# A change to a kernel

A Trainium2 kernel in raw Bass. Each change is traced through the code before it is run; then its result is given, and at the end why.

## The inputs

The reference program's inputs, by name, type and shape:

~~~text
x: float32 [16, 512, 128]
adj: float32 [512, 512]
L0_gnn_Wg0: float32 [128, 128]
L0_gnn_bg0: float32 [128]
L0_gnn_Wg1: float32 [128, 128]
L0_gnn_bg1: float32 [128]
L0_gnn_Wih: float32 [4, 512, 128]
L0_gnn_Whh: float32 [4, 512, 128]
L0_gnn_bih: float32 [4, 512]
L0_gnn_bhh: float32 [4, 512]
L1_gnn_alpha_train: float32 [512]
L1_gnn_w: float32 [128, 128]
L1_gnn_d: float32 [128]
L1_gnn_fc_in_w: float32 [128, 128]
L1_gnn_fc_in_b: float32 [128]
L2_gnn_W1: float32 [128, 128]
L2_gnn_b1: float32 [128]
L2_gnn_W2: float32 [128, 128]
L2_gnn_b2: float32 [128]
L3_gnn_W_lin: float32 [128, 128]
L3_gnn_W_val: float32 [128, 128]
L3_gnn_a: float32 [4, 32]
L3_gnn_W_out: float32 [128, 128]
L3_gnn_src: int32 [256]
L3_gnn_dst: int32 [256]
~~~

## The kernel

This version passes the check below. Parts that the changes do not touch are left out, as marked.

~~~python
from contextlib import ExitStack
import concourse.bass as bass
from concourse import mybir
F32 = mybir.dt.float32
I32 = mybir.dt.int32
ALU = mybir.AluOpType
ACT = mybir.ActivationFunctionType
AX = mybir.AxisListType
ds = bass.ds
P = 128
N = 512
C = N // P
B = 16
D = 128
TINY = 1e-30
HOUSE = N - 2
class Link:
    def __init__(self, eng, sem, lag=0):
        self.eng, self.sem, self.lag, self.n = eng, sem, lag, 0
# ... lines 20 to 24 left out
    def start(self, ins):
        self.n += 1
        ins.then_inc(self.sem, 1)
    def wait(self, back=0):
# ... lines 29 to 40 left out
def take(eng, sem, n=1):
# ... lines 42 to 48 left out
    def sem(name):
        return ctx.enter_context(nc.semaphore(name))
    return sb, ps, sem
def laplacian(nc, k, adj, x):
    with ExitStack() as ctx:
        sb, ps, sem = allocators(nc, ctx)
# ... lines 55 to 67 left out
        pool_link = sem("lap_pool_link")
        block = ctx.enter_context(nc.Block())
        @block.sync
        def _(sp):
            sp.dma_start(k.adj[:], adj.rearrange("(c p) m -> p c m", p=P)).then_inc(adj_loaded, 16)
            for c in range(C):
                sp.dma_start(k.x[:, c], x[:, c * P:(c + 1) * P, :].rearrange("b p d -> p b d")).then_inc(k.x_loaded, 16)
        @block.gpsimd
        def _(pool):
            link = Link(pool, pool_link)
            link(pool.memset(k.ones[:], 1.0))
            pool.affine_select(out=k.ident[:], in_=k.ones[:], compare_op=ALU.is_equal, fill=0.0, base=0,
                               pattern=[[-1, P]], channel_multiplier=1).then_inc(consts, 1)
            pool.iota(k.iota[:], pattern=[[1, N]], base=0, channel_multiplier=0,
                      allow_small_or_imprecise_dtypes=True).then_inc(consts, 1)
            pool.iota(k.node[:], pattern=[[P, C]], base=0, channel_multiplier=1,
                      allow_small_or_imprecise_dtypes=True).then_inc(consts, 1)
        @block.tensor
        def _(pe):
            pe.wait_ge(adj_loaded, 16)
            pe.wait_ge(consts, 3)
            for c in range(C):
                if c >= 2:
                    pe.wait_ge(turn_used, c - 1)
                for r in range(C):
                    last = pe.transpose(turned[:, c % 2, r * P:(r + 1) * P],
                                        k.adj[:, r, c * P:(c + 1) * P], k.ident[:])
                last.then_inc(turn_ready, 1)
            pe.wait_ge(diag_ready, C)
            for c in range(C):
                last = pe.matmul(dinv_row[:, c * P:(c + 1) * P], k.ones[:], dsel[:, c, :], start=True, stop=True)
            last.then_inc(row_ready, 1)
        @block.scalar
        def _(act):
            act.wait_ge(deg_ready, 1)
            act.activation(sums[:, 5, :], sums[:, 4, :], ACT.Sqrt).then_inc(root_ready, 1)
        @block.vector
        def _(dve):
            link = Link(dve, dve_link)
# ... lines 107 to 119 left out
            link(dve.tensor_tensor(deg, deg, diag, ALU.subtract))
            link(dve.tensor_scalar(good, deg, 0.0, None, ALU.is_gt))
            link(dve.tensor_tensor(deg, deg, good, ALU.mult))
            link(dve.tensor_tensor(deg, deg, good, ALU.subtract))
# ... lines 124 to 140 left out
            for c in range(C):
                here = k.neg[:, c, c * P:(c + 1) * P]
                link(dve.scalar_tensor_tensor(out=here, in0=k.ident[:], scalar=tmp[:, c:c + 1], in1=here,
                                              op0=ALU.mult, op1=ALU.add))
NB = 32
DELTA = 2.0 ** -50
def tridiagonal(nc, k):
    with ExitStack() as ctx:
        sb, ps, sem = allocators(nc, ctx)
        BF16 = mybir.dt.bfloat16
        PARTS = 3
# ... lines 152 to 154 left out
        below = sb("below", [P, C, N])
        first = sb("first", [P, C, N])
        vwv = sb("vwv", [P, C, NB + 3, 4])
        x_parts = sb("x_parts", [P, C, PARTS], BF16)
        x_rest = sb("x_rest", [P, C])
# ... lines 160 to 165 left out
        corr_ae = sb("corr_ae", [P, 2, C])
        v_y_ae = sb("v_y_ae", [P, 2, C, PARTS + 1])
        y = sb("y", [P, C])
        inv_mask = sb("inv_mask", [P, C])
        vt_half = sb("vt_half", [P, C])
        v = sb("v", [P, C])
        x_scaled = sb("x_scaled", [P, C])
        y_scaled = sb("y_scaled", [P, C])
        side = sb("side", [P, C])
# ... lines 175 to 177 left out
        tiny = sb("tiny", [P, 1])
        off_panel = sb("off_panel", [P, NB])
# ... lines 180 to 187 left out
        set_up = sem("set_up")
        dve_did = sem("tri_dve_did")
        opened = sem("panel_opened")
        norm_ready = sem("norm_ready2")
        coef_ready = sem("coef_ready")
        row_ready = sem("row_ready2")
        product_ready = sem("product_ready")
        dot_ready = sem("dot_ready")
        root_ready = sem("root_ready2")
        e_ready = sem("e_ready")
        column_ready = sem("column_ready")
        vt_ready = sem("vt_ready")
        half_ready = sem("half_ready")
        turned_ready = sem("turned_ready")
        sides_ready = sem("sides_ready")
        change_ready = sem("change_ready")
# ... lines 204 to 209 stand in the diff
        panels = [(p, p * NB, min(NB, HOUSE - p * NB), p * NB // P) for p in range(N // NB)]
        pos = {}
        def window(c, start, steps):
# ... lines 213 to 228 stand in the diff
            def mark(ins, *name):
                did[0] += 1
                ins.then_inc(dve_did, 1)
                pos[name] = did[0]
            def after(*name):
                dve.wait_ge(dve_did, pos[name])
            def after_all():
                dve.wait_ge(dve_did, did[0])
            dve.wait_ge(set_up, 5)
            mark(dve.memset(vwv[:], 0.0), "clear")
            mark(dve.memset(v_y_ae[:], 0.0), "clear")
            mark(dve.tensor_scalar(A[:], k.neg[:], -1.0, None, ALU.mult), "A")
            after("clear")
            mark(dve.tensor_copy(vwv[:, :, 0, 2], first[:, :, 0]), "e", 0)
            after("A")
            mark(dve.tensor_tensor(y_scaled[:], A[:, :, 0], below[:, :, 0], ALU.mult), "x masked")
            after("x masked")
            mark(dve.scalar_tensor_tensor(out=vwv[:, :, 0, 1], in0=vwv[:, :, 0, 2], scalar=DELTA, in1=y_scaled[:],
                                          op0=ALU.mult, op1=ALU.add), "x", 0)
            mark(dve.scalar_tensor_tensor(out=x_parts[:, :, 0], in0=vwv[:, :, 0, 2], scalar=DELTA, in1=y_scaled[:],
                                          op0=ALU.mult, op1=ALU.add), "x0")
            after("x0")
            mark(dve.tensor_tensor(xx[:], vwv[:, :, 0, 1:3].rearrange("p c t -> p t c"),
                                   vwv[:, :, 0, 1].unsqueeze(1).broadcast_to([P, 2, C]), ALU.mult), "xx")
            mark(dve.tensor_tensor(x_rest[:], vwv[:, :, 0, 1], x_parts[:, :, 0], ALU.subtract), "x_rest")
            mark(dve.tensor_tensor(x_parts[:, :, 1], vwv[:, :, 0, 1], x_parts[:, :, 0], ALU.subtract), "x1")
            after("x1")
            mark(dve.tensor_tensor(x_parts[:, :, 2], x_rest[:], x_parts[:, :, 1], ALU.subtract), "x2", 0)
            mark(dve.tensor_reduce(xx_sum[:], xx[:], AX.X, ALU.add), "xx", 0)
            after_all()
            dve.sem_clear(dve_did)
            did[0] = 0
            dve.nop().then_inc(opened, 1)
            def split(p, c0):
# ... lines 263 to 265 left out
                n_casts = sum(2 * (C - pc0) for pp, _, _, pc0 in panels if pp < p and pc0 < C - 1)
                for i, r in enumerate(range(c0, C)):
                    dve.wait_ge(cast_ready, n_casts + i + 1)
                    mark(dve.tensor_tensor(rest[:, r, o:N], A[:, r, o:N], parts[:, 0, r, o:N], ALU.subtract), "rest", p, r)
                for i, r in enumerate(range(c0, C)):
                    dve.wait_ge(cast_ready, n_casts + (C - c0) + i + 1)
                    mark(dve.tensor_tensor(parts[:, 2, r, o:N], rest[:, r, o:N], parts[:, 1, r, o:N], ALU.subtract),
                         "split", p)
            def step(j, row, c0, last):
                n = C - c0
                here, there = j % 2, 1 - j % 2
                x, e = vwv[:, c0:C, here, 1], vwv[:, c0:C, here, 2]
                x_next, e_next = vwv[:, c0:C, there, 1], vwv[:, c0:C, there, 2]
                s, alpha = norm_of(n)[:, 0:1], norm_of(n)[:, 1:2]
                nb, h = off_panel[:, j:j + 1], tau_panel[:, j:j + 1]
                mask = below[:, c0:C, row + 1]
                corr, ae = corr_ae[:, 0, c0:C], corr_ae[:, 1, c0:C]
                w = vwv[:, c0:C, 2 + j, 1]
                def scaled(out, by):
                    return dve.tensor_tensor(out.rearrange("p c (j t) -> p c j t", t=2), vwv[:, c0:C, 2:2 + j, 0:2],
                                             by.rearrange("p (j t) -> p j t", t=2).unsqueeze(1).broadcast_to([P, n, j, 2]),
# ... lines 287 to 293 left out
                mark(dve.tensor_scalar(sgn, alpha, 0.0, 0.5, ALU.is_ge, ALU.subtract), "sgn")
# ... lines 295 to 297 left out
                after("q")
                mark(dve.scalar_tensor_tensor(out=q2, in0=q, scalar=s, in1=root[:], op0=ALU.mult, op1=ALU.add), "q2")
                if j:
                    after("prod_e")
                else:
                    dve.wait_ge(panel_kept, row // NB)
                mark(dve.tensor_reduce(ae, prod_e[:, c0:C, 0:1 + 2 * j], AX.X, ALU.add), "ae", row)
                after("q2")
                mark(dve.tensor_tensor(nb, q2, sgn, ALU.mult), "nb")
                after("nb")
                mark(dve.scalar_tensor_tensor(out=h, in0=nb, scalar=alpha, in1=s, op0=ALU.mult, op1=ALU.add), "h")
                mark(dve.scalar_tensor_tensor(out=v[:, c0:C], in0=e, scalar=nb, in1=x, op0=ALU.mult, op1=ALU.add), "v")
                dve.wait_ge(e_ready, row + 1)
                mark(dve.reciprocal(inv_nb, nb), "inv_nb")
                after("h")
                mark(dve.reciprocal(tau, h), "tau", row)
                if j:
                    dve.wait_ge(coef_ready, row - row // NB)
                    mark(scaled(prod[:, c0:C, 0:2 * j], coef[:, 0:2 * j]), "prod")
                    after("prod")
                    mark(dve.tensor_reduce(corr, prod[:, c0:C, 0:2 * j], AX.X, ALU.add), "corr")
                else:
                    mark(dve.memset(corr, 0.0), "corr")
                after("corr")
                if n > 1:
                    mark(dve.tensor_tensor(v_y_ae[:, :, c0:C, PARTS], corr_ae[:, :, c0:C],
                                           v[:, c0:C].unsqueeze(1).broadcast_to([P, 2, n]), ALU.mult), "v_corr_ae")
                    dve.wait_ge(product_ready, row + 1)
                    mark(dve.tensor_tensor(v_y_ae[:, 0, c0:C, 0:PARTS], product[:, c0:C, :],
                                           v[:, c0:C].unsqueeze(2).broadcast_to([P, n, PARTS]), ALU.mult), "v_y")
                    mark(dve.tensor_reduce(y[:, c0:C], product[:, c0:C, :], AX.X, ALU.add), "y_base")
                    after("v_y")
                    mark(dve.tensor_reduce(pp_sum[:], v_y_ae[:, :, c0:C, :].rearrange("p t c i -> p t (c i)"), AX.X, ALU.add),
                         "pp", row)
# ... lines 332 to 351 stand in the diff
                after("y_kept")
# ... lines 353 to 358 stand in the diff
                mark(dve.scalar_tensor_tensor(out=k2, in0=nb, scalar=v2, in1=v1, op0=ALU.mult, op1=ALU.add), "k2")
                if n >= 3:
# ... lines 361 to 382 stand in the diff
                    after("on_pairs")
                    mark(dve.tensor_reduce(on_pairs_sum[:, 0:2 * j + 2], on_pairs[:, c0:C, 0:2 * j + 2].rearrange("p c f -> p f c"),
                                           AX.X, ALU.add), "on_pairs", row + 1)
            changed = 0
            for p, base, steps, c0 in panels:
                o = c0 * P
                if p == 0:
                    split(0, 0)
                for j in range(steps):
                    step(j, base + j, c0, j == steps - 1)
# ... lines 393 to 398 stand in the diff
                dve.nop().then_inc(opened, 1)
                for r in range(c0, C):
                    changed += 1
                    dve.wait_ge(change_ready, changed)
                    mark(dve.tensor_tensor(A[:, r, o:N], A[:, r, o:N], change[:, r, o:N], ALU.add), "changed", p + 1, r)
                if p + 1 < len(panels):
                    split(p + 1, panels[p + 1][3])
            after_all()
            for c in range(C):
                mark(dve.tensor_tensor(first[:, c, 0:P], A[:, c, c * P:(c + 1) * P], k.ident[:], ALU.mult), "diag")
            after("diag")
            mark(dve.tensor_scalar(first[:, 0, P:2 * P], k.ident[:], A[:, C - 1, N - 2:N - 1], None, ALU.mult), "last")
            after("last")
            dve.nop().then_inc(set_up, 1)
            dve.wait_ge(set_up, 7)
            dve.wait_ge(panel_kept, len(panels))
# ... lines 415 to 420 stand in the diff
                n = C - c0
                if n >= 3:
                    pe.matmul(norm_of(n), k.ones[:], xx_sum[:], start=True, stop=True).then_inc(norm_ready, 1)
                    return
                for c in range(c0, C):
                    last = pe.matmul(norm_of(n), vwv[:, c, j % 2, 1:2].broadcast_to([P, P]), vwv[:, c, j % 2, 1:3],
                                     start=(c == c0), stop=(c == C - 1))
                last.then_inc(norm_ready, 1)
            def coefs(j, c0):
                if c0 == C - 1:
                    pe.matmul(coef[:, 0:2 * j].rearrange("p (j t) -> p j t", t=2), vwv[:, c0, j % 2, 1:2].broadcast_to([P, P]),
                              vwv[:, c0, 2:2 + j, 1:3], start=True, stop=True).then_inc(coef_ready, 1)
                else:
                    pe.matmul(coef[:, 0:2 * j], k.ones[:], on_pairs_sum[:, 0:2 * j], start=True, stop=True)\
                        .then_inc(coef_ready, 1)
            def row_of(row, j, c0):
                c = (row + 1) // P
                pe.matmul(row_e[:, 0:2 * j].rearrange("p (j t) -> p j t", t=2), vwv[:, c, j % 2, 2:3].broadcast_to([P, P]),
                          vwv[:, c, 2:2 + j, 1:3], start=True, stop=True).then_inc(row_ready, 1)
            def products(c0):
                if c0 == C - 1:
                    last = pe.matmul(product[:, c0, 0:1], A[:, c0, c0 * P:N], vwv[:, c0, x_slot, 1:2],
                                     start=True, stop=True)
                else:
                    for r in range(c0, C):
                        for c in range(c0, C):
                            for i in range(PARTS):
                                last = pe.matmul(product[:, r, 0:PARTS], parts[:, i, c, r * P:(r + 1) * P], x_parts[:, c, :],
# ... lines 449 to 451 left out
            pe.wait_ge(opened, 1)
            for p, base, steps, c0 in panels:
                n = C - c0
                for j in range(steps):
                    row = base + j
                    x_slot = j % 2
                    if row:
                        pe.wait_ge(e_ready, row)
                        pe.wait_ge(vt_ready, row)
                    if n <= 2:
                        if j:
                            pe.wait_ge(dve_did, pos["x", row])
                        norm(j, c0)
                    if j:
                        pe.wait_ge(dve_did, pos["w", row - 1])
                        row_of(row, j, c0)
                    if n >= 3:
                        if j:
                            pe.wait_ge(dve_did, pos["xx", row])
                        norm(j, c0)
                        if j:
                            pe.wait_ge(dve_did, pos["on_pairs", row])
# ... lines 474 to 481 stand in the diff
                            pe.wait_ge(dve_did, pos["on_pairs", row])
                        coefs(j, c0)
                    if n > 1:
                        pe.wait_ge(dve_did, pos["pp", row])
                        pe.matmul(totals[:, 0:2], k.ones[:], pp_sum[:], start=True, stop=True).then_inc(dot_ready, 1)
                    else:
                        pe.wait_ge(dve_did, pos["pp", row])
                        pe.matmul(totals[:, 0:2], v[:, c0:C].broadcast_to([P, P]), corr_ae[:, :, c0], start=True, stop=True)\
                            .then_inc(dot_ready, 1)
                o = c0 * P
                pe.wait_ge(vt_ready, base + steps)
                pe.wait_ge(dve_did, pos["w", base + steps - 1])
                for i in range(2):
                    for c in range(c0, C):
                        last = pe.transpose(change[0:4 * steps, i, c * P:(c + 1) * P], window(c, i, steps), k.ident[:])
                last.then_inc(turned_ready, 1)
                pe.wait_ge(sides_ready, 2 * (p + 1))
                for r in range(c0, C):
                    pe.matmul(change[:, r, o:N], vw_t[0:4 * steps, r * P:(r + 1) * P], wv_t[0:4 * steps, o:N],
                              start=True, stop=True).then_inc(change_ready, 1)
                pe.wait_ge(opened, p + 2)
            pe.wait_ge(set_up, 6)
            for c in range(C):
                pe.matmul(change[:, 0, c * P:(c + 1) * P], k.ones[:], first[:, c, 0:P], start=True, stop=True)
            pe.matmul(change[:, 1, 0:P], k.ones[:], first[:, 0, P:2 * P], start=True, stop=True).then_inc(set_up, 1)
        @block.scalar
        def _(act):
            def casts(p, c0, where):
# ... lines 510 to 512 left out
                for r in range(c0, C):
                    if p:
                        act.wait_ge(dve_did, pos["changed", p, r])
                    act.copy(parts[:, 0, r, o:N], A[:, r, o:N]).then_inc(cast_ready, 1)
                for r in range(c0, C):
                    act.wait_ge(dve_did, pos["rest", p, r])
                    act.copy(parts[:, 1, r, o:N], rest[:, r, o:N]).then_inc(cast_ready, 1)
            act.wait_ge(set_up, 5)
            act.wait_ge(opened, 1)
            for p, base, steps, c0 in panels:
                n = C - c0
                casts(p, c0, None)
                for j in range(steps):
                    row = base + j
                    if j == 0:
                        if n == 1:
                            act.wait_ge(dve_did, pos["changed", p, C - 1])
                        act.copy(prod_e[:, c0:C, 0], A[:, c0:C, row + 1]).then_inc(column_ready, 1)
                    act.wait_ge(norm_ready, row + 1)
                    act.activation(root[:], norm_of(n)[:, 0:1], ACT.Sqrt, bias=tiny[:]).then_inc(root_ready, 1)
                    act.copy(vwv[:, c0:C, 1 - j % 2, 2], first[:, c0:C, row + 1]).then_inc(e_ready, 1)
                    act.wait_ge(dve_did, pos["tau", row])
                    act.activation(vwv[:, c0:C, 2 + j, 0:3:2], v[:, c0:C].unsqueeze(2).broadcast_to([P, n, 2]), ACT.Copy,
                                   scale=tau).then_inc(vt_ready, 1)
                    act.wait_ge(vt_ready, row + 1)
                    act.activation(vt_half[:, c0:C], vwv[:, c0:C, 2 + j, 0], ACT.Copy, scale=0.5).then_inc(half_ready, 1)
                    if j + 1 < steps:
                        act.wait_ge(dve_did, pos["ae", row])
                        act.copy(prod_e[:, c0:C, 0], A[:, c0:C, row + 2]).then_inc(column_ready, 1)
                act.wait_ge(turned_ready, p + 1)
                act.copy(wv_t[0:4 * steps, c0 * P:N], change[0:4 * steps, 1, c0 * P:N]).then_inc(sides_ready, 1)
                act.activation(k.off[:, base:base + steps], off_panel[:, 0:steps], ACT.Copy, scale=-1.0)
                act.copy(k.tau[:, base:base + steps], tau_panel[:, 0:steps])
                act.copy(k.refl[:, c0:C, base:base + steps], vwv[:, c0:C, 2:2 + steps, 0])
                act.wait_ge(opened, p + 2)
                act.drain().then_inc(panel_kept, 1)
ROUNDS = 4
CUTS = 15
BLOCK = 8
SPLITS = (N // 32, N // 16, N // 8, N // 4, N // 2)
def eigenvalues(nc, k):
    L = C * CUTS
# ... lines 555 to 557 left out
    with ExitStack() as ctx:
        sb, ps, sem = allocators(nc, ctx)
# ... lines 560 to 564 left out
        steps = sb("steps", [P, CUTS])
# ... lines 566 to 578 left out
        whole = sb("whole", [P, 1])
# ... lines 580 to 597 left out
        set_up = sem("eig_set_up")
        dve_link = sem("eig_dve_link")
        block = ctx.enter_context(nc.Block())
        flat = cut[:].rearrange("p g j -> p (g j)")
        @block.scalar
        def _(act):
            act.nop().then_inc(poly_free, 2)
            with act.Fori(0, (1 + ROUNDS) * H // BLOCK // 2) as _:
                for b in range(2):
                    take(act, poly_full)
                    take(act, sign_free)
                    act.activation(sign[:, b], poly[:, b, :, 1:BLOCK + 2, :], ACT.Sign).then_inc(sign_full, 1)
                    act.drain().then_inc(poly_free, 1)
                    take(act, both_full)
                    take(act, agree_free)
                    act.activation(agree[:], both[:, :, 0:BLOCK * L], ACT.Abs).then_inc(agree_full, 1)
        @block.tensor
        def _(pe):
            pe.nop().then_inc(sign_free, 2)
            pe.nop().then_inc(agree_free, 1)
            pe.wait_ge(set_up, 2)
            def rows_of(b, way, s):
                return sign[:, b, way, s:s + BLOCK, :].rearrange("p s l -> p (s l)")
            def sweep():
                take(pe, total_clear)
                pe.matmul(total[:], identb[:], zero[:], start=True, stop=True, skip_group_check=True)
                with pe.Fori(0, H // BLOCK // 2) as _:
                    for b in range(2):
                        take(pe, sign_full)
                        for way in range(2):
                            here = both[:, way, 0:BLOCK * L]
                            pe.matmul(here, identb[:], rows_of(b, way, 0), start=True, stop=False)
                            last = pe.matmul(here, identb[:], rows_of(b, way, 1), start=False, stop=True)
# ... lines 631 to 648 left out
        def _(dve):
            link = Link(dve, dve_link)
            dve.memset(zero[:], 0.0).then_inc(set_up, 1)
            dve.tensor_copy(identb[:], k.ident[:]).then_inc(set_up, 1)
# ... lines 653 to 655 left out
            for way, src in ((0, k.off[:, 0:H - 1]), (1, k.off[:, H:N - 1][:, ::-1])):
# ... lines 657 to 659 left out
            link(magnitude(dve, k.work[:], k.off[:]))
# ... lines 661 to 663 left out
            link(dve.tensor_scalar(bound[:], bound[:], TINY, None, ALU.add))
# ... lines 665 to 671 left out
            link(dve.tensor_scalar(whole[:], k.node[:, 0:1], float(L), None, ALU.mult))
            link(dve.tensor_scalar(number[:], k.iota[:, 1:L + 1], whole[:], None, ALU.add))
# ... lines 674 to 677 left out
            pair = Link(dve, dve_link, lag=1)
            def sweep():
# ... lines 680 to 682 left out
                for i in range(H // BLOCK // 4):
                    for turn in range(4):
                        b = turn % 2
                        for s in range(BLOCK):
                            row = i * (4 * BLOCK) + (turn * BLOCK + s)
                            last = s == BLOCK - 1
                            for way in range(2):
                                pair(dve.scalar_tensor_tensor(out=term[:, way, :], in0=flat, scalar=rows[:, way, row:row + 1],
                                                              in1=poly[:, b, way, s + 1, :], op0=ALU.subtract, op1=ALU.mult))
# ... lines 692 to 694 left out
                            for way in range(2):
                                pair(dve.scalar_tensor_tensor(out=poly[:, b, way, s + 2, :], in0=poly[:, b, way, s, :],
                                                              scalar=off2[:, way, row:row + 1], in1=term[:, way, :],
                                                              op0=ALU.mult, op1=ALU.subtract))
                                if last and way == 0:
                                    pair(dve.tensor_tensor(size[:], size2[:, :, 0, :], size2[:, :, 1, :], ALU.max))
                                elif last:
# ... lines 702 to 706 left out
                        pair.now(dve.tensor_tensor(poly[:, 1 - b, :, 0:2, :], newest,
                                                   size[:].bitcast(F32).unsqueeze(2).broadcast_to([P, 2, 2, L]), ALU.mult))
                    pair.restart()
                p0, p1, r0, r1 = (poly[:, 0, way, s, :] for way in range(2) for s in range(2))
                e = k.off[:, H - 1:H]
# ... lines 712 to 715 left out
                link(dve.tensor_tensor(m[0], m[0], m[1], ALU.subtract))
# ... lines 717 to 720 left out
                link(dve.tensor_tensor(m[0], m[0], m[3], ALU.subtract))
# ... lines 722 to 738 left out
            with dve.Fori(0, ROUNDS) as _:
                link(dve.tensor_scalar(width[:], width[:], 1.0 / (CUTS + 1), None, ALU.mult))
                link(dve.tensor_scalar(steps[:], k.iota[:, 1:CUTS + 1], width[:], None, ALU.mult))
                link(dve.tensor_tensor(cut[:], steps[:].unsqueeze(1).broadcast_to([P, C, CUTS]),
                                       k.lam[:].unsqueeze(2).broadcast_to([P, C, CUTS]), ALU.add))
                link.restart()
                sweep()
                link(dve.tensor_tensor(fewer[:], count[:].rearrange("p (g j) -> p g j", g=C),
                                       need[:].unsqueeze(2).broadcast_to([P, C, CUTS]), ALU.is_ge))
# ... lines 748 to 754 left out
def diffusion_terms(nc, k):
    dt = 1.0 / STEPS
    from math import comb
    with ExitStack() as ctx:
        sb, ps, sem = allocators(nc, ctx)
# ... lines 760 to 771 left out
        block = ctx.enter_context(nc.Block())
        ready = [0]
        @block.vector
        def _(dve):
            link = Link(dve, dve_link)
            dve.wait_ge(sig, 1)
            link(dve.tensor_scalar(half[:], half[:], 0.5 * dt, None, ALU.mult))
            link(dve.tensor_tensor(S[:], k.adj_t[:], half[:].unsqueeze(1).broadcast_to([P, C, N]), ALU.mult))
            link(dve.tensor_scalar(keep[:], half[:], -1.0, 1.0 - dt, ALU.mult, ALU.add))
            for c in range(C):
                here = slice(c * P, (c + 1) * P)
                link(dve.tensor_tensor(keep[:, here], keep[:, here], k.ident[:], ALU.mult))
                link(dve.tensor_tensor(S[:, c, here], S[:, c, here], keep[:, here], ALU.add))
# ... lines 785 to 810 left out
        def _(act):
            act.activation(half[:], k.alpha[:], ACT.Sigmoid).then_inc(sig, 1)
        @block.tensor
        def _(pe):
            pe.wait_ge(dve_link, ready[1])
            pe.matmul(bank[:, 0, 0:D], k.sq_t[:, 0, :], scaled[:], start=True, stop=True).then_inc(pe_done, 1)
            for j in range(2, STEPS + 1):
                pe.wait_ge(dve_link, ready[j])
                pe.matmul(bank[:, j % 2, 0:D], W[:], power[:, j - 1, :], start=True, stop=True).then_inc(pe_done, 1)
            pe.wait_ge(dve_link, ready[STEPS + 2])
            for i in range(STEPS + 1):
                pe.matmul(bank[:, 2 + i // 4, (i % 4) * D:(i % 4 + 1) * D], k.w[:, 4, :], pi[:, i, :], start=True, stop=True)
                last = pe.matmul(bank[0:1, 5 + i // 4, (i % 4) * D:(i % 4 + 1) * D], k.cols[:, 33:34], pi[:, i, :],
                                 start=True, stop=True)
            last.then_inc(pe_done, 1)
def vectors_and_diffusion(nc, k):
    with ExitStack() as ctx:
        sb, ps, sem = allocators(nc, ctx)
# ... lines 829 to 840 left out
        gam, mask = k.adj, k.u
# ... lines 842 to 851 left out
        block = ctx.enter_context(nc.Block())
        @block.gpsimd
        def _(pool):
            pool.wait_ge(top_ready, 1)
            pool.partition_all_reduce(one[:, 1:2], one[:, 0:1], P, bass.bass_isa.ReduceOp.max).then_inc(tops_ready, 1)
# ... lines 857 to 885 left out
        def _(pe):
            for n, step in enumerate(ORDER):
                kind, i = step[0], step[1]
                here = bank[:, n % 8, :]
                first = max(n - 7, needed(step) + 1)
                if first > 0:
                    pe.wait_ge(free, first)
                if kind == "turn":
                    for c in range(C):
                        last = pe.transpose(here[:, c * P:(c + 1) * P], k.S[:, c, i * P:(i + 1) * P], k.ident[:])
                elif kind in ("square", "cube"):
                    right = k.S if kind == "square" else S2
                    for c in range(C):
                        last = pe.matmul(here, S_rows[:, c, i * P:(i + 1) * P], right[:, c, :], start=(c == 0),
                                         stop=(c == C - 1))
                elif kind in ("once", "twice"):
                    by = k.S if kind == "once" else S2
                    for c in range(C):
                        last = pe.matmul(here, k.x[:, c, i, :], by[:, c, :], start=(c == 0), stop=(c == C - 1))
                elif kind == "sum":
                    by = S2 if i else k.S
                    for c in range(C):
                        last = pe.matmul(here[0:1, :], k.ones[:, 0:1], by[:, c, :], start=(c == 0), stop=(c == C - 1))
                elif kind == "bias":
                    for nt in range(C):
                        there = here[:, nt * D:(nt + 1) * D]
                        for j in range(3):
                            left = sums[0:1, j - 1, nt * P:(nt + 1) * P] if j else k.ones[0:1, :]
                            last = pe.matmul(there, left, k.r[:, 3 * i + j, :], start=(j == 0), stop=(j == 2 and i == 2))
                        if i < 2:
                            for c in range(C):
                                last = pe.matmul(there, S3[:, c, nt * P:(nt + 1) * P], bias[:, (i + 1) % 2, c, :],
                                                 start=False, stop=(c == C - 1))
                else:
                    q, g, nt = step
                    def ahead(c):
                        return pe.matmul(here, S3[:, c, nt * P:(nt + 1) * P],
                                         held(q, g + 1, c).rearrange("p b d -> p (b d)"), start=(c == 0),
                                         stop=(c == C - 1 and g == 1))
                    if g < 2:
                        pe.wait_ge(free, max(first, place[q, g + 1, 0] + 1))
                        ahead(0)
                    for b in range(4):
                        for j in range(3):
                            last = pe.matmul(here[:, b * D:(b + 1) * D], turned(q * 4 + b, j)[:, nt * P:(nt + 1) * P],
# ... lines 931 to 940 left out
        def _(act):
            for n, step in enumerate(ORDER):
                kind, i = step[0], step[1]
                here = bank[:, n % 8, :]
# ... lines 945 to 954 left out
                elif kind == "sum":
                    to, here = sums[:, i, :], here[0:1, :]
                elif kind == "bias":
                    to = bias[:, i % 2, :, :].rearrange("p c d -> p (c d)")
                else:
                    q, g, nt = step
                    to, here = held(q, g, nt), here.rearrange("p (b d) -> p b d", d=D)
                act.copy(to, here).then_inc(free, 1)
        @block.vector
        def _(dve):
# ... lines 965 to 1025 left out
            tol, se, ae = one[:, 2:3], one[:, 3:4], one[:, 4:5]
# ... lines 1027 to 1074 left out
def back_transform(nc, k):
    LEVELS = 7
    with ExitStack() as ctx:
        sb, ps, sem = allocators(nc, ctx)
# ... lines 1079 to 1091 left out
        block = ctx.enter_context(nc.Block())
        @block.gpsimd
        def _(pool):
            pool.affine_select(out=upper[:], in_=k.ones[:], compare_op=ALU.is_gt, fill=0.0, base=0,
                               pattern=[[1, P]], channel_multiplier=-1).then_inc(consts, 1)
# ... lines 1097 to 1193 left out
def load(nc, k, ins):
    with ExitStack() as ctx:
        sb, ps, sem = allocators(nc, ctx)
# ... lines 1197 to 1204 left out
        pool_link = sem("load_pool_link")
        vec = sem("vectors_loaded")
        block = ctx.enter_context(nc.Block())
        @block.sync
        def _(sp):
            sp.wait_ge(k.x_loaded, 16 * C)
        @block.scalar
        def _(act):
            def get(to, name, view):
                act.dma_start(to, view(ins[name])).then_inc(loaded, 16)
            get(wih[:], "L0_gnn_Wih", lambda w: w.rearrange("s (g r) d -> r (s g) d", r=P))
            get(whh[:], "L0_gnn_Whh", lambda w: w.rearrange("s (g r) d -> r (s g) d", r=P))
            for i, name in enumerate(("L1_gnn_w", "L3_gnn_W_lin", "L3_gnn_W_val", "L3_gnn_W_out")):
                get(square[:, i, :], name, lambda w: w)
            for i, name in enumerate(("L0_gnn_Wg0", "L0_gnn_Wg1", "L2_gnn_W1", "L2_gnn_W2", "L1_gnn_fc_in_w")):
                get(k.w[:, i, :], name, lambda w: w)
            act.wait_ge(loaded, 16 * 11)
        @block.gpsimd
        def _(pool):
            pool.dma_start(stack[0:16, :], ins["L0_gnn_bih"].rearrange("s (g r) -> (s g) r", r=P)).then_inc(vec, 16)
            pool.dma_start(stack[16:32, :], ins["L0_gnn_bhh"].rearrange("s (g r) -> (s g) r", r=P)).then_inc(vec, 16)
            for i, name in enumerate(("L2_gnn_b1", "L1_gnn_fc_in_b", "L1_gnn_d")):
                pool.dma_start(stack[32 + i:33 + i, :], ins[name].rearrange("(o r) -> o r", o=1)).then_inc(vec, 16)
            pool.dma_start(stack[35:36, :], ins["L3_gnn_a"].rearrange("(o h) j -> o (h j)", o=1)).then_inc(vec, 16)
            for i, name in enumerate(("L0_gnn_bg0", "L0_gnn_bg1", "L2_gnn_b2")):
                pool.dma_start(k.rows[:, i, :], ins[name].rearrange("(o r) -> o r", o=1)).then_inc(vec, 16)
            pool.dma_start(k.alpha[:], ins["L1_gnn_alpha_train"].rearrange("(o n) -> o n", o=1)
                           .broadcast_to([P, N])).then_inc(vec, 16)
            for i, name in enumerate(("L3_gnn_src", "L3_gnn_dst")):
                pool.dma_start(k.edge_row[:, i, :], ins[name].rearrange("(o e) -> o e", o=1)
                               .broadcast_to([P, E])).then_inc(vec, 16)
            pool.wait_ge(vec, 16 * 12)
            pool.nop().then_inc(pool_link, 1)
        @block.tensor
        def _(pe):
            pe.wait_ge(loaded, 16 * 11)
            pe.wait_ge(pool_link, 1)
            for j, src in enumerate((wih, whh)):
                if j:
                    pe.wait_ge(used, 1)
                for s in range(4):
                    for g in range(4):
                        last = pe.transpose(area[:, s, g * P:(g + 1) * P], src[:, s * 4 + g, :], k.ident[:])
                last.then_inc(turned, 1)
            pe.wait_ge(used, 2)
            for i in range(4):
                pe.transpose(area[:, 0, i * P:(i + 1) * P], square[:, i, :], k.ident[:])
            pe.transpose(area[:, 1, 0:36], stack[0:36, :], k.ident[0:36, 0:36]).then_inc(turned, 1)
        @block.vector
        def _(dve):
            for j, to in enumerate((k.wih_t, k.whh_t)):
                dve.wait_ge(turned, j + 1)
                dve.tensor_copy(to[:], area[:].rearrange("p s (g r) -> p (s g) r", r=P)).then_inc(used, 1)
            dve.wait_ge(turned, 3)
            dve.tensor_copy(k.sq_t[:], area[:, 0, :].rearrange("p (i m) -> p i m", m=P)).then_inc(used, 1)
            dve.tensor_copy(k.cols[:], area[:, 1, 0:36]).then_inc(used, 1)
            dve.wait_ge(used, 4)
            dve.tensor_tensor(k.gate_bias[:], k.cols[:, 0:16], k.cols[:, 16:32], ALU.add).then_inc(used, 1)
            dve.wait_ge(used, 5)
def graph_conv(nc, k):
    with ExitStack() as ctx:
        sb, ps, sem = allocators(nc, ctx)
# ... lines 1267 to 1275 left out
        block = ctx.enter_context(nc.Block())
# ... lines 1277 to 1316 left out
        def _(dve):
            dve.wait_ge(ready[3], 1)
            dve.tensor_copy(bias[:], bank[3][:, 0, 0:D]).then_inc(bias_ready, 1)
            dve.tensor_copy(rowsum[:], bank[3][0:1, 1, :])
            dve.drain().then_inc(done[1], 1)
            dve.wait_ge(bias_ready, 1)
            for i in range(B + 2):
                if i < B:
                    dve.wait_ge(ready[0], i + 1)
                    if i >= 2:
                        dve.wait_ge(ready[1], i - 1)
                    dve.tensor_copy(spread[:, i % 2, :], bank[0][:, i % 2, :]).then_inc(done[0], 1)
                b = i - 2
                if 0 <= b:
                    dve.wait_ge(ready[2], b + 1)
                    if b >= 2:
                        dve.wait_ge(ready[3], b)
                    dve.tensor_tensor(mixed[:, b % 2, :, :], bank[2][:, b % 2, :].rearrange("p (c d) -> p c d", d=D),
                                      bias[:].unsqueeze(1).broadcast_to([P, C, D]), ALU.add).then_inc(done[2], 1)
        @block.scalar
        def _(act):
            for i in range(B + 3):
                b = i - 1
                if 0 <= b < B:
                    act.wait_ge(ready[1], b + 1)
                    if b >= 2:
                        act.wait_ge(ready[2], b - 1)
                    act.activation(hidden[:, b % 2, :], bank[1][:, b % 2, :], ACT.Relu).then_inc(done[1], 1)
                b = i - 3
                if 0 <= b < B:
                    act.wait_ge(ready[3], b + 2)
                    act.activation(k.h[:, b, :], bank[3][:, b % 2, :], ACT.Relu).then_inc(done[3], 1)
def lstms(nc, k):
    with ExitStack() as ctx:
        sb, ps, sem = allocators(nc, ctx)
# ... lines 1352 to 1364 left out
        block = ctx.enter_context(nc.Block())
# ... lines 1366 to 1447 left out
        _, ps, sem = allocators(nc, ctx)
# ... lines 1449 to 1451 left out
        block = ctx.enter_context(nc.Block())
        @block.tensor
        def _(pe):
            for b in range(B):
                if b >= 4:
                    pe.wait_ge(used, b - 3)
                for c in range(C):
                    last = pe.transpose(bank[:, b % 4, c * P:(c + 1) * P], k.h[:, b, c * P:(c + 1) * P], k.ident[:])
                last.then_inc(ready, 1)
        @block.vector
        def _(dve):
            for b in range(B):
                dve.wait_ge(ready, b + 1)
                xb = k.x[:, :, b, :]
                dve.tensor_tensor(xb, xb, bank[:, b % 4, :].rearrange("p (c d) -> p c d", d=D), ALU.add)\
                    .then_inc(used, 1)
def layer_norm(nc, k, tag, out=None):
    R = C * B
    with ExitStack() as ctx:
        sb, _, sem = allocators(nc, ctx)
# ... lines 1472 to 1481 left out
        block = ctx.enter_context(nc.Block())
        @block.scalar
        def _(act):
            for c in range(C):
                act.wait_ge(centred, c + 1)
                act.activation(sq[:, c], k.x[:, c], ACT.Square).then_inc(squared, 1)
            act.wait_ge(var_ready, 1)
            act.activation(root[:], var[:], ACT.Sqrt).then_inc(root_ready, 1)
        @block.vector
        def _(dve):
            link = Link(dve, dve_link)
            per = lambda t, c: t[:, c * B:(c + 1) * B]
            for c in range(C):
                link(dve.tensor_reduce(per(mean, c), k.x[:, c], AX.X, ALU.add))
                link(dve.tensor_scalar(per(mean, c), per(mean, c), 1.0 / D, None, ALU.mult))
                dve.tensor_tensor(k.x[:, c], k.x[:, c], per(mean, c).unsqueeze(2).broadcast_to([P, B, D]),
                                  ALU.subtract).then_inc(centred, 1)
            for c in range(C):
                dve.wait_ge(squared, c + 1)
                link(dve.tensor_reduce(per(var, c), sq[:, c], AX.X, ALU.add))
            dve.tensor_scalar(var[:], var[:], 1.0 / D, 1e-5, ALU.mult, ALU.add).then_inc(var_ready, 1)
            dve.wait_ge(root_ready, 1)
            link(dve.reciprocal(root[:], root[:]))
            for c in range(C):
                link(dve.tensor_tensor(k.x[:, c], k.x[:, c], per(root, c).unsqueeze(2).broadcast_to([P, B, D]),
                                       ALU.mult))
        @block.sync
        def _(sp):
            if out is not None:
                for c in range(C):
                    sp.wait_ge(dve_link, 3 * C + 2 + c)
                    sp.dma_start(out[:, c * P:(c + 1) * P, :].rearrange("b p d -> p b d"), k.x[:, c]).then_inc(stored, 16)
                sp.wait_ge(stored, 16 * C)
def turn_x(nc, k):
    with ExitStack() as ctx:
        _, ps, sem = allocators(nc, ctx)
# ... lines 1518 to 1521 left out
        block = ctx.enter_context(nc.Block())
        @block.tensor
        def _(pe):
            for b in range(B):
                if b >= 4:
                    pe.wait_ge((used_dve, used_act)[b % 2], (b - 4) // 2 + 1)
                for c in range(C):
                    last = pe.transpose(bank[:, b % 4, c * P:(c + 1) * P], k.x[:, c, b, :], k.ident[:])
                last.then_inc(ready, 1)
        @block.vector
        def _(dve):
            for b in range(0, B, 2):
                dve.wait_ge(ready, b + 1)
                dve.tensor_copy(k.h[:, b, :], bank[:, b % 4, :]).then_inc(used_dve, 1)
        @block.scalar
        def _(act):
            for b in range(1, B, 2):
                act.wait_ge(ready, b + 1)
                act.copy(k.h[:, b, :], bank[:, b % 4, :]).then_inc(used_act, 1)
def spectral(nc, k):
    with ExitStack() as ctx:
        sb, ps, sem = allocators(nc, ctx)
# ... lines 1544 to 1552 left out
        block = ctx.enter_context(nc.Block())
# ... lines 1554 to 1591 left out
        def _(dve):
# ... lines 1593 to 1595 left out
            for i in range(B + 2):
# ... lines 1597 to 1602 left out
                if 0 <= b:
                    dve.wait_ge(ready[2], b + 1)
                    dve.tensor_tensor(res[:, :, b, :], bank[2][:, b % 2, :].rearrange("p (c d) -> p c d", d=D),
                                      bias[:].unsqueeze(1).broadcast_to([P, C, D]), ALU.add).then_inc(done[2], 1)
# ... lines 1607 to 1613 left out
        def _(act):
            for b in range(B):
                act.wait_ge(ready[1], b + 1)
                if b >= 2:
                    act.wait_ge(ready[2], b - 1)
                act.activation(hid[:, b % 2, :], bank[1][:, b % 2, :], ACT.Relu, bias=k.cols[:, 32:33])\
                    .then_inc(done[1], 1)
E = 256
HEADS = 4
EC = E // P
def attention(nc, k):
    DH = D // HEADS
    with ExitStack() as ctx:
        sb, ps, sem = allocators(nc, ctx)
# ... lines 1628 to 1637 left out
        mask = sb("amask", [P, EC, E])
# ... lines 1639 to 1658 left out
        block = ctx.enter_context(nc.Block())
        @block.gpsimd
        def _(pool):
            pool.memset(a_cols[:], 0.0).then_inc(pool_done, 1)
# ... lines 1663 to 1753 left out
        def _(act):
            act.wait_ge(to_act, 1)
            act.activation(log_row[:], tmp[:, 0, :], ACT.Ln).then_inc(act_done, 1)
            act.wait_ge(to_act, 2)
            act.activation(score[:], top[:], ACT.Exp).then_inc(act_done, 1)
        @block.vector
        def _(dve):
# ... lines 1761 to 1779 left out
            for h in range(HEADS):
                here = slice(h * DH, (h + 1) * DH)
# ... lines 1782 to 1862 left out
        sb, _, sem = allocators(nc, ctx)
# ... lines 1864 to 1886 left out
            k.refl = sb("refl", [P, C, N])
            k.tau = sb("tau", [P, N])
            k.off = sb("off", [P, N])
# ... lines 1890 to 1933 left out
~~~

## The check

Each version is built for the chip and then run in the instruction-level simulator with its race detector on. The run must end, and the outputs must be finite and agree with the reference within bounds. A version can fail by a data race, a semaphore race, a deadlock, NaN or inf, wrong values, a read of memory that it has not written, or a refusal by the build. The simulator fills memory that was never written with NaN and refuses most reads of bytes that still belong to an earlier tile.

## Change 1, to the kernel above

~~~diff
--- before.py
+++ after.py
@@ -204,6 +204,9 @@
         cast_ready = sem("cast_ready")
         panel_kept = sem("panel_kept")
         pool_link = sem("tri_pool_link")
+        scaled_ready = sem("x_scaled_ready")
+        side_ready = sem("side_ready")
+        parts_ready = sem("x_parts_ready")
         block = ctx.enter_context(nc.Block())
         q, q2, sgn, inv_nb, tau, k2 = (sc[:, i:i + 1] for i in range(6))
         v1, v2 = totals[:, 0:1], totals[:, 1:2]
@@ -213,16 +216,6 @@
             return vwv[:, c].rearrange("p j t -> p (j t)")[:, 8 + start:8 + start + 4 * steps]
         def norm_of(n):
             return totals[:, 2:4] if n >= 3 else change[:, 0, 0:2]
-        @block.gpsimd
-        def _(pool):
-            link = Link(pool, pool_link)
-            link(pool.memset(below[:], 1.0))
-            link(pool.affine_select(out=first[:], in_=below[:], compare_op=ALU.is_equal, fill=0.0, base=-1,
-                                    pattern=[[P, C], [-1, N]], channel_multiplier=1))
-            pool.affine_select(out=below[:], in_=below[:], compare_op=ALU.is_gt, fill=0.0, base=0,
-                               pattern=[[P, C], [-1, N]], channel_multiplier=1).then_inc(set_up, 1)
-            for t, value in ((k.refl, 0.0), (k.tau, 0.0), (k.off, 0.0), (tiny, TINY * 1e-6)):
-                pool.memset(t[:], value).then_inc(set_up, 1)
         @block.vector
         def _(dve):
             did = [0]
@@ -332,20 +325,16 @@
                 else:
                     dve.wait_ge(product_ready, row + 1)
                     mark(dve.tensor_tensor(corr, product[:, c0, 0:1], corr, ALU.add), "pp", row)
-                mark(dve.tensor_scalar(inv_mask[:, c0:C], mask, inv_nb, None, ALU.mult), "inv_mask")
                 if n > 1:
                     after("y_base")
-                    mark(dve.tensor_tensor(y[:, c0:C], y[:, c0:C], corr, ALU.add), "y")
+                    mark(dve.tensor_tensor(y[:, c0:C], y[:, c0:C], corr, ALU.add), "whole", row)
                     whole = y[:, c0:C]
                 else:
                     whole = corr
-                after("inv_mask")
-                mark(dve.scalar_tensor_tensor(out=x_scaled[:, c0:C], in0=x, scalar=tau, in1=inv_mask[:, c0:C], op0=ALU.mult,
-                                              op1=ALU.mult), "x_scaled")
-                if n > 1:
-                    after("y")
-                mark(dve.tensor_tensor(y_scaled[:, c0:C], whole, inv_mask[:, c0:C], ALU.mult), "y_scaled")
-                mark(dve.scalar_tensor_tensor(out=side[:, c0:C], in0=ae, scalar=nb, in1=whole, op0=ALU.mult, op1=ALU.add), "side")
+                    pos["whole", row] = pos["pp", row]
+                after("whole", row)
+                mark(dve.scalar_tensor_tensor(out=y_scaled[:, c0:C], in0=whole, scalar=inv_nb, in1=mask, op0=ALU.mult,
+                                              op1=ALU.mult), "y_scaled")
                 after("y_scaled")
                 mark(dve.scalar_tensor_tensor(out=y_scaled[:, c0:C], in0=e_next, scalar=-DELTA, in1=y_scaled[:, c0:C],
                                               op0=ALU.mult, op1=ALU.add), "y_kept")
@@ -353,6 +342,7 @@
                 def next_x(out):
                     return dve.scalar_tensor_tensor(out=out, in0=x_scaled[:, c0:C], scalar=v1, in1=y_scaled[:, c0:C],
                                                     op0=ALU.mult, op1=ALU.subtract)
+                dve.wait_ge(scaled_ready, row + 1)
                 dve.wait_ge(dot_ready, row + 1)
                 mark(next_x(x_next), "x", row + 1)
                 dve.wait_ge(half_ready, row + 1)
@@ -361,22 +351,17 @@
                     after("x", row + 1)
                     mark(dve.tensor_tensor(xx[:, :, c0:C], vwv[:, c0:C, there, 1:3].rearrange("p c t -> p t c"),
                                            x_next.unsqueeze(1).broadcast_to([P, 2, n]), ALU.mult), "xx")
+                dve.wait_ge(side_ready, row + 1)
                 after("k2")
                 mark(dve.scalar_tensor_tensor(out=w, in0=vt_half[:, c0:C], scalar=k2, in1=side[:, c0:C], op0=ALU.mult,
                                               op1=ALU.subtract), "w", row)
                 if n > 1:
-                    mark(next_x(x_parts[:, c0:C, 0]), "x0")
+                    mark(next_x(x_parts[:, c0:C, 0]), "x0", row + 1)
                 if n >= 3:
                     after("xx")
                     mark(dve.tensor_reduce(xx_sum[:], xx[:, :, c0:C], AX.X, ALU.add), "xx", row + 1)
-                if n > 1:
-                    after("x0")
-                    mark(dve.tensor_tensor(x_parts[:, c0:C, 1], x_next, x_parts[:, c0:C, 0], ALU.subtract), "x1")
-                    mark(dve.tensor_tensor(x_rest[:, c0:C], x_next, x_parts[:, c0:C, 0], ALU.subtract), "x_rest")
-                    after("x_rest")
-                    mark(dve.tensor_tensor(x_parts[:, c0:C, 2], x_rest[:, c0:C], x_parts[:, c0:C, 1], ALU.subtract),
-                         "x2", row + 1)
                 if n > 1 and not last:
+                    after("w", row)
                     mark(dve.tensor_tensor(on_pairs[:, c0:C, 0:2 * j + 2].rearrange("p c (j t) -> p c j t", t=2),
                                            vwv[:, c0:C, 2:3 + j, 1:3],
                                            x_next.unsqueeze(2).unsqueeze(3).broadcast_to([P, n, j + 1, 2]), ALU.mult), "on_pairs")
@@ -393,6 +378,8 @@
                 dve.wait_ge(turned_ready, p + 1)
                 dve.wait_ge(half_ready, base + steps)
                 dve.tensor_copy(vw_t[0:4 * steps, o:N], change[0:4 * steps, 0, o:N]).then_inc(sides_ready, 1)
+                if c0 < C - 1:
+                    dve.wait_ge(parts_ready, base + steps)
                 after_all()
                 dve.sem_clear(dve_did)
                 did[0] = 0
@@ -415,6 +402,38 @@
             mark(dve.tensor_copy(k.diag[:], change[:, 0, :]), "diag")
             mark(dve.tensor_copy(k.off[:, N - 2:N - 1], change[:, 1, P - 1:P]), "off")
             after_all()
+        @block.gpsimd
+        def _(pool):
+            link = Link(pool, pool_link)
+            link(pool.memset(below[:], 1.0))
+            link(pool.affine_select(out=first[:], in_=below[:], compare_op=ALU.is_equal, fill=0.0, base=-1,
+                                    pattern=[[P, C], [-1, N]], channel_multiplier=1))
+            pool.affine_select(out=below[:], in_=below[:], compare_op=ALU.is_gt, fill=0.0, base=0,
+                               pattern=[[P, C], [-1, N]], channel_multiplier=1).then_inc(set_up, 1)
+            for t, value in ((k.refl, 0.0), (k.tau, 0.0), (k.off, 0.0), (tiny, TINY * 1e-6)):
+                pool.memset(t[:], value).then_inc(set_up, 1)
+            for p, base, steps, c0 in panels:
+                n = C - c0
+                pool.wait_ge(opened, p + 1)
+                link(pool.memset(x_rest[:], 0.0))
+                for j in range(steps):
+                    row = base + j
+                    here, there = j % 2, 1 - j % 2
+                    x, x_next = vwv[:, c0:C, here, 1], vwv[:, c0:C, there, 1]
+                    nb, whole = off_panel[:, j:j + 1], (y[:, c0:C] if n > 1 else corr_ae[:, 0, c0:C])
+                    pool.wait_ge(dve_did, pos["tau", row])
+                    link(pool.tensor_scalar(x_scaled[:, c0:C], x, tau, inv_nb, ALU.mult, ALU.mult))
+                    pool.tensor_tensor(x_scaled[:, c0:C], x_scaled[:, c0:C], below[:, c0:C, row + 1], ALU.mult)\
+                        .then_inc(scaled_ready, 1)
+                    link(pool.tensor_tensor(side[:, c0:C], corr_ae[:, 1, c0:C], nb.broadcast_to([P, n]), ALU.mult))
+                    pool.wait_ge(dve_did, pos["whole", row])
+                    pool.tensor_tensor(side[:, c0:C], side[:, c0:C], whole, ALU.add).then_inc(side_ready, 1)
+                    if n > 1:
+                        pool.wait_ge(dve_did, pos["x0", row + 1])
+                        link.start(pool.tensor_tensor(x_parts[:, c0:C, 1], x_next, x_parts[:, c0:C, 0], ALU.subtract))
+                        link(pool.tensor_tensor(x_rest[:, c0:C], x_next, x_parts[:, c0:C, 0], ALU.subtract))
+                        pool.tensor_tensor(x_parts[:, c0:C, 2], x_rest[:, c0:C], x_parts[:, c0:C, 1], ALU.subtract)\
+                            .then_inc(parts_ready, 1)
         @block.tensor
         def _(pe):
             def norm(j, c0):
@@ -474,8 +493,8 @@
                             coefs(j, c0)
                     if j == 0:
                         pe.wait_ge(dve_did, pos["split", p] if n > 1 else pos["changed", p, C - 1])
-                    elif n > 1:
-                        pe.wait_ge(dve_did, pos["x2", row])
+                    if n > 1 and row:
+                        pe.wait_ge(parts_ready, row)
                     products(c0)
                     if j and n <= 2:
                         if n == 2:
~~~

### Trace

1. The hunks in order.
 - (a) Three semaphores are added: `scaled_ready`, `side_ready`, `parts_ready`.
 - (b) The gpsimd block leaves its place before the vector block.
 - (c) DVE loses `inv_mask`, `x_scaled` and `side`. `y_scaled` becomes whole * inv_nb * mask, and the mark `"whole", row` is new.
 - (d) DVE waits `scaled_ready` before `next_x`.
 - (e) DVE waits `side_ready` before `w`, `x0` gains a row key, the x1/x_rest/x2 work goes, and `after("w", row)` precedes `on_pairs`.
 - (f) DVE waits `parts_ready` at panel end if `c0 < C - 1`.
 - (g) The gpsimd block returns after the vector block with a loop over panels that writes x_rest, x_scaled, side, and x_parts slots 1 and 2.
 - (h) PE waits `parts_ready >= row` where it waited for `"x2"`.

2. Build order. Does `pos["tau", row]` exist when the pool body is traced? The vector block, whose `mark` calls fill `pos`, now stands first. For n == 1 the key comes from `pos["whole", row] = pos["pp", row]`. `pos["x0", row + 1]` is read under `n > 1`, where the mark is made on every row, the last included. The remaining `after("x0")` in the set-up uses the set-up's own unkeyed mark. Names resolve.

3. Operands. Every pool operand with a printed allocation is from `sb`. `sc` (tau, inv_nb) is allocated in omitted lines, but the tuple of its columns stands apart from `totals`, and ACT already uses tau as its `scale`. `pool.tensor_scalar(..., tau, inv_nb, ALU.mult, ALU.mult)` has two [P,1] scalars of one tensor, hence one dtype. `nb.broadcast_to([P, n])` matches the [P, n] slices for n = 4 down to 1. The bf16 x_parts mix is the same subtraction DVE did. No pool operand is `product`, `totals` or `change`, so the rule in the Trainium skill's PSUM page that GpSimd cannot touch PSUM is kept.

4. Does the pool's `tau` wait cover all that its first ops read? In `step` the marks run ae, nb, h, v, inv_nb, tau. The counter rises by one per marked DVE instruction, and that page gives VectorE's queue as strict FIFO, so reaching the tau position covers nb, inv_nb and `corr_ae[:, 1]`. The x operand was marked one row earlier, or in the set-up before `opened`. `below` was written by pool itself, but `opened` follows DVE's `set_up` wait of 5, which includes that write.

5. Run row 0: p = 0, c0 = 0, n = 4.
 - Pool waits `opened >= 1`, clears x_rest (DVE's set-up uses ended at `after_all`), then waits for tau.
 - It writes x_scaled under `link`, masks it, and scaled_ready becomes 1.
 - It forms side = ae * nb, waits for `whole`, adds y, and side_ready becomes 1.
 - DVE computes y_scaled after `whole`, waits scaled_ready 1 and dot_ready 1, writes x, waits side_ready 1, writes w, then x0.
 - Pool sees x0, does x1 and x_rest, waits on both, does x2, and parts_ready becomes 1.
 - PE at row 1 waits `parts_ready >= 1`.
 
 The body of `Link.__call__` is left out; its uses elsewhere show it increments and waits. The waits form a forward chain, so nothing circles.

6. Can DVE overwrite what pool is still reading at row + 1? `inv_nb`, `tau`, `ae`, `nb` and `y` are read before the `scaled_ready` or `side_ready` increments, and DVE waits both within row. For n == 1, `whole` is corr, rewritten only in the next row, after `side_ready`. That answers no for these.

7. The other direction: can pool overwrite x_scaled or side while DVE reads them? Pool's writes for row + 1 follow the tau mark of row + 1, later on DVE than x, x0 and w of row. Across panels, `after_all` and `opened` order them too.

8. x_parts deserves a middle trip, row 100.
 - DVE's x0 of this row overwrites slot 0. DVE had waited `product_ready >= 101`; PE issued those products after `parts_ready >= 100`, so pool's earlier x1, x_rest and x2 are finished.
 - Pool then writes slots 1 and 2 after x0, hence after those PE reads too.
 - x_rest rewritten by pool is covered by the same chain, since x2 of row 99 incremented parts_ready to 100.
 - The vwv x slot that DVE rewrites was last read by pool in row 99's x1/x_rest and in this row's x_scaled; `product_ready` covers the first and `scaled_ready` the second.

9. Semaphore clear. Can `dve.sem_clear(dve_did)` meet an outstanding pool wait? Panel 0 ends with base + steps = 32. Pool's last wait there is x0 of row 32, before the x2 that brings parts_ready to 32, and DVE waits for 32. Panel 11 ends at 384 with c0 = 2. From panel 12, c0 = 3, pool has no x0 wait; its last is `whole`, released before `side_ready`, which DVE waits for in the step. Pool touches dve_did in panel p only after `opened >= p + 1`, posted after the clear. Both cases close.

10. PE at panel starts: row 32 with j = 0 waits `split` and `parts_ready >= 32`, and row 0 uses x_parts from the set-up, complete before `opened`. At row 384 n is 1 and `products` reads vwv, not x_parts. Final count 384; no wait asks for more.

11. Removed DVE waits. `after("x_rest")` also used to cover w before `on_pairs`, which reads `vwv[:, c0:C, 2:3 + j, 1:3]`, slot 2 + j included. `after("w", row)` replaces it, and x precedes w. `after("inv_mask")` and `after("y")` protected y_scaled; `after("whole", row)` stands for both, since inv_nb is marked earlier. `xx_sum` keeps `after("xx")`.

12. Could the new multiplication order bring inf * 0? Previously (x * tau) * (mask * inv_nb), now ((x * tau) * inv_nb) * mask. The element at row + 1 is now scaled before being masked. With x only DELTA (about 9e-16), s is near 8e-31, nb near 9e-16, h near 1.6e-30, so x * tau is near 5e14 and the product near 6e29, under the fp32 maximum. Earlier elements of x are exact zeros by the previous mask. Whole * inv_nb at masked entries is of the size of unmasked ones. The values stay finite and equal up to rounding.

13. Counts: pool_link reaches 2 + 16 + 4 * 384 + 2 * 126 = 1806. No printed line sets a ceiling for a semaphore value.

14. Weighing: no fault follows from the printed lines. The riskiest new access is pool's late use of dve_did and x_parts around a panel's end, closed by `dve.wait_ge(parts_ready, base + steps)`. The residual doubt is the omitted `Link` body and `sc` allocation. The version is expected to pass.

Verdict before the run: it passes the check (chance of passing: 85 in 100).

### Result

The version passed the check. It also gave the right result on a Trainium2 chip.

## Why change 1 passed

A near version failed with a semaphore race:

~~~text
SemaphoreRace: DVE (I-1953) clears semaphore 112:tri_dve_did from 868 to 0 and is not ordered after Pool (I-25998)'s wait for it >= 21, which this update can make false again: on hardware the wait may pass before that, after it, or never.
~~~

From that version to this one:

~~~diff
--- before.py
+++ after.py
@@ -413,7 +413,8 @@
             for t, value in ((k.refl, 0.0), (k.tau, 0.0), (k.off, 0.0), (tiny, TINY * 1e-6)):
                 pool.memset(t[:], value).then_inc(set_up, 1)
-            pool.wait_ge(opened, 1)
             for p, base, steps, c0 in panels:
                 n = C - c0
+                pool.wait_ge(opened, p + 1)
+                link(pool.memset(x_rest[:], 0.0))
                 for j in range(steps):
                     row = base + j
~~~

The weakest place is the panel boundary, where DVE runs `dve.sem_clear(dve_did)` and position numbers restart at 0. A wait for a small position is already true on the old count. In the near version Pool waited `opened` once, before the loop, so its first wait of a later panel, `pool.wait_ge(dve_did, pos["tau", row])`, had nothing behind it but the previous panel's work. The message shows this: the clear from 868 to 0 is not ordered after a Pool wait for 21. That wait is likely the tau wait of panel 1, 2 or 3: 4 "changed" marks plus 8 split marks make 12, and the ninth mark of the step gives 21, if the left-out lines hold one mark, "q".

Here `pool.wait_ge(opened, p + 1)` stands inside the loop. DVE's nop raises `opened` to p + 1 after the clear, so Pool's later waits see only the new count. ACT and PE already had `wait_ge(opened, p + 2)`. The other side, Pool's last waits before the clear, is held by `dve.wait_ge(parts_ready, base + steps)`, and for n == 1 by `side_ready`.

The rule comes from the message and the code. The near version also lacks the x_rest memset; no run separates the two lines.

The trace in hindsight. Step 9 decided it: "Pool touches dve_did in panel p only after `opened >= p + 1`" is the ordering the near version lacked. Step 8 is false where it says "last read by pool in row 99's x1/x_rest and in this row's x_scaled". At row 100, j = 4, so DVE rewrites slot 1; row 99's x1 and row 100's x_scaled read slot 0. Slot 1 was last read in row 98's x1/x_rest and row 99's x_scaled, both still ordered. The 1806 of step 13 recounts correctly. Steps 3 and 5 leaned on the left-out `sc` allocation and `Link` body, and step 12 on the left-out lines that compute `q`; the pass settles those, and the chip run the semaphore count of step 13, for this kernel.

To carry over. When an engine joins a loop that waits on a counter cleared each trip, check that its first wait of each trip follows a signal posted after that clear, and that its last wait of the trip is acknowledged before the clear.
